# A change to a kernel

A Trainium2 kernel in raw Bass. Each change is traced through the code before it is run; then its result is given, and at the end why.

## The inputs

From the reference program:

~~~python
kernel_name = 'mk_seq_preln_d1_jaxref_r8_1a4e0c'
~~~

The reference program's inputs, by name, type and shape:

~~~text
L0_attn_x: float32 [1, 2048, 128]
L0_attn_W_spin: float32 [128, 128]
L0_attn_b_spin: float32 [128]
L0_attn_W_global: float32 [128, 128]
L0_attn_W_J: float32 [128, 128]
L0_attn_beta: float32 [1]
L0_ffn_w_ln1: float32 [128]
L0_ffn_Wq: float32 [128, 1024]
L0_ffn_Wkva: float32 [128, 48]
L0_ffn_Wkvb: float32 [16, 512]
L0_ffn_Wo: float32 [1024, 128]
L0_ffn_w_ln2: float32 [128]
L0_ffn_Wgate: float32 [128, 8]
L0_ffn_expert_bias: float32 [8]
L0_ffn_Wg: float32 [8, 128, 64]
L0_ffn_Wu: float32 [8, 128, 64]
L0_ffn_Wd: float32 [8, 64, 128]
L0_ffn_sWg: float32 [1, 128, 64]
L0_ffn_sWu: float32 [1, 128, 64]
L0_ffn_sWd: float32 [1, 64, 128]
~~~

## The kernel

This version passes the check below. Parts that the changes do not touch are left out, as marked.

~~~python
from contextlib import ExitStack
import concourse.bass as bass
from concourse import mybir
from concourse.alu_op_type import AluOpType as ALU
F32 = mybir.dt.float32
F32R = mybir.dt.float32r
U32 = mybir.dt.uint32
ACT = mybir.ActivationFunctionType
AX = mybir.AxisListType
P = 128
N = 2048
NB = N // P
GB = 4
NG = NB // GB
BANK = 512
H = 16
HG = 4
LAT = 16
ROPE = 32
NOPE = 32
KD = LAT + ROPE
VW = 32
EXPERT_BLOCKS = ((0, 4), (4, 4), (8, 4), (12, 3), (15, 1))
E = 8
EI = 64
EPS = 1e-5
BIG = 1e30
SCALE_A = 1.0 / float(P) ** 0.5
SCALE_B = 0.125
SLOTS = 16
AV_LAG = 3
Y_LAG = 3
PREP = 50
NM_LEAD = 6
ST_BANKS = (0, 1)
MX_BANKS = (2, 4, 5)
SB, MB = len(ST_BANKS), len(MX_BANKS)
def key_blocks(i):
    return [i] + list(range(i))
EARLY = 8
def plan_layers():
    def project(i):
        return [("xr", i), ("qp", i, 0), ("qp", i, 1)]
    def stack(i):
        return [("tk", i)] + [("tq", i, g) for g in range(4)]
    def maxima(i):
        return [("mx", i, h, c) for h in range(H) for c in range(i // 4 + 1)]
    def experts(t):
        steps = [("hx", t), ("lg", t), ("eg", t, 0), ("lx", t), ("eu", t, 0), ("rt", t), ("eg", t, 1), ("eu", t, 1)]
        steps += [("eg", t, 2), ("eu", t, 2), ("ec", t, 0), ("eg", t, 3), ("eu", t, 3), ("ec", t, 1), ("eg", t, 4), ("eu", t, 4)]
        return steps + [("ec", t, 2), ("ec", t, 3), ("ed", t)]
    early = {}
    for n, steps in ((9, project(0)), (10, project(1) + stack(0)), (11, project(2) + stack(1)), (12, stack(2)), (13, project(3))):
        for m, step in enumerate(steps):
            early[n, EARLY - len(steps) + m] = step
    first, second = maxima(0), maxima(1)
    plan = []
    for n in range(NB // 2):
        plan += [("lf", n)] + first[2 * n:2 * n + 2]
    plan.append(("nm", 0))
    for n in range(NB // 2):
# ... lines 62 to 66 left out
    for i in range(NB):
# ... lines 68 to 82 left out
        for n, (g, j) in enumerate(tiles):
            plan.append(("st", i, g, j))
            if g == 3:
                wait = AV_LAG + (4 if j == i and i > 0 else 0)
                late.append((slot + wait, len(late), ("av", i, j)))
            if n == count - 1:
                for m, kind in enumerate(("yt", "yn", "yo")):
# ... lines 90 to 103 left out
def build(nc, x, w_spin, b_spin, w_global, w_j, beta, w_ln1, w_ln2, w_nope, w_all, w_kv, w_out,
          w_gate, e_bias, w_eg, w_eu, w_ed, w_sd, ident, future, iota, cos, sin, out):
    early, plan = plan_layers()
    empties = {"lt": "dve", "xr": "act", "qp": "act", "tq": "act", "tk": "act", "nm": "act", "yt": "dve", "yn": "act", "yo": "dve",
               "hx": "act", "lg": "dve", "eg": "act", "eu": "dve", "ec": "dve", "ed": "dve"}
    turn, emptied, tally = {}, [], {"act": 0, "dve": 0}
    all_steps = [early[at] for at in sorted(early)] + plan
    max_no, tile_no, av_no = {}, {}, {}
    for step in all_steps:
        if step[0] in empties:
# ... lines 114 to 127 left out
    def av_count(n):
        i, _, j = tile_keys[n]
        return av_no["av", i, j] + 1
    def chunk(i, c):
        k0, k1 = c * BANK, min((c + 1) * BANK, (i + 1) * P)
        return k0, k1, (i * P - k0 if k1 == (i + 1) * P else k1 - k0)
    ctx = ExitStack()
    with ctx:
        def sb(name, shape, dt=F32):
            return ctx.enter_context(nc.sbuf_tensor(name, shape, dt))
        def sem(name):
            return ctx.enter_context(nc.semaphore(name))
        psum = ctx.enter_context(nc.psum_tensor("psum", [P, 8, BANK], F32))
        wsp = sb("wsp", [P, P]); wgl = sb("wgl", [P, P]); wj = sb("wj", [P, P])
        bsp = sb("bsp", [P, 1]); bet = sb("bet", [P, 1]); ln1 = sb("ln1", [P, 1]); ln2 = sb("ln2", [P, 1])
        wall = sb("wall", [P, H + 1, KD]); wkv = sb("wkv", [P, 4, LAT])
# ... lines 144 to 146 left out
        idn = sb("idn", [P, P]); fut = sb("fut", [P, P]); iot = sb("iot", [P, E])
# ... lines 148 to 151 left out
        wnope = staging[:, 0:4 * P].rearrange("p (k c) -> p k c", k=4)
        wout = staging[:, 4 * P:8 * P].rearrange("p (k c) -> p k c", k=4)
        kv_diag = staging[:, 8 * P:8 * P + 4 * HG * LAT].rearrange("p (k c) -> p k c", k=4)
# ... lines 155 to 157 left out
        wvo = sb("wvo", [P, 2, P])
        X = sb("X", [P, NB, P]); X1 = X; Y = sb("Y", [P, NB, P]); YR = sb("YR", [P, NB, P])
# ... lines 160 to 162 left out
        mean_parts = sb("mean_parts", [P, NG]); mean_sum = sb("mean_sum", [P, 1]); mean_b = sb("mean_b", [P, P]); gi = sb("gi", [P, P])
# ... lines 164 to 174 left out
        def take(count):
            nonlocal used
            used += count
            return region[:, used - count:used]
# ... lines 179 to 208 left out
        crec = take(NB)
        comb = take(NB * E).rearrange("p (b e) -> p b e", b=NB)
        tg = take(BANK); gs = take(BANK); ga = take(BANK)
        hT = take(5 * BANK).rearrange("p (k n) -> p k n", k=5)
        comb_b = take(GB * E * EI).rearrange("p (b n) -> p b n", b=GB)
        res = take(BANK)
        x_in = [sem(f"x_in{t}") for t in range(NG)]; w_in = sem("w_in"); w2_in = sem("w2_in")
        const_set = sem("const_set"); k_one_set = sem("k_one_set"); kv_zero = sem("kv_zero"); kv_placed = sem("kv_placed")
        idr_ready = sem("idr_ready"); sd_half = sem("sd_half")
        absorb_filled = sem("absorb_filled"); absorb_ready = sem("absorb_ready")
        x_stats = sem("x_stats"); x_mom = sem("x_mom"); x_var = sem("x_var"); x_rstd = sem("x_rstd"); xn_ready = sem("xn_ready")
        xnT_filled = sem("xnT_filled"); xnT_ready = sem("xnT_ready")
        s_filled = sem("s_filled"); s_ready = sem("s_ready"); st_filled = sem("st_filled"); st_ready = sem("st_ready")
        mean_step = sem("mean_step"); gi_filled = sem("gi_filled"); gi_ready = sem("gi_ready"); sg_ready = sem("sg_ready")
# ... lines 223 to 235 left out
        route = sem("route"); comb_ready = sem("comb_ready"); lexp_ready = sem("lexp_ready")
        ga_done = sem("ga_done")
        out_done = [sem(f"out_done{t}") for t in range(len(EXPERT_BLOCKS))]
        block = ctx.enter_context(nc.Block())
        x_view = x.rearrange("(b p) c -> p b c", p=P)
        out_view = out.rearrange("(b p) c -> p b c", p=P)
        first_loads = [(idn, ident), (wsp, w_spin), (bsp, b_spin), (wgl, w_global), (wj, w_j), (bet, beta)]
        later_loads = [(ln1, w_ln1), (ln2, w_ln2), (wnope, w_nope), (wall, w_all), (wkv, w_kv), (wout, w_out),
                       (wgate, w_gate), (ebias, e_bias), (weg, w_eg), (weu, w_eu), (wed, w_ed), (wsd, w_sd),
                       (fut, future), (iot, iota), (cs, cos), (sn, sin)]
        W1 = 16 * len(first_loads)
        W2 = 16 * len(later_loads)
        def tokens(t):
            return slice(t * BANK, (t + 1) * BANK)
        def group(t):
            return slice(t * GB, (t + 1) * GB)
        def expert_tokens(t):
            first, count = EXPERT_BLOCKS[t]
            return slice(first * P, (first + count) * P)
        def expert_blocks(t):
            first, count = EXPERT_BLOCKS[t]
            return slice(first, first + count)
        def bank4(b):
            return psum[:, b, :].rearrange("p (a c) -> p a c", a=GB)
        def misc(T):
            return psum[:, 7 if T < len(early) else 6 + (T - len(early)) % 2, :]
        def turn_before(T):
            E0 = len(early)
            return T - 1 if 0 < T < E0 else T - 2 if T >= E0 + 2 else None
        def wait_emptied(eng, T):
            who, count = emptied[T]
            eng.wait_ge(act_emptied if who == "act" else dve_emptied, count)
        HALVES = ((0, 1 + H // 2), (1 + H // 2, 1 + H))
        ROUTE_STEPS = 12
        @block.sync
        def _(sp):
            for t in range(NG):
                sp.dma_start(X[:, group(t), :], x_view[:, group(t), :]).then_inc(x_in[t], 16)
                if t == 0:
                    for dst, src in first_loads:
                        sp.dma_start(dst[:], src).then_inc(w_in, 16)
            for dst, src in later_loads:
                sp.dma_start(dst[:], src).then_inc(w2_in, 16)
            for step in plan:
                if step[0] == "nm":
                    i = step[1]
                    wait_emptied(sp, turn[step])
                    sp.dma_start(qT[2 * KD:2 * KD + 1, i % 3, :].bitcast(F32), neg_maxT[:, :].bitcast(F32)).then_inc(max_row_in, 16)
                elif step[0] == "ed":
                    t = step[1]
                    wait_emptied(sp, turn[step])
                    count = EXPERT_BLOCKS[t][1]
                    sp.dma_start(out_view[:, expert_blocks(t), :], res[:, 0:count * P].rearrange("p (b c) -> p b c", b=count)).then_inc(out_done[t], 16)
            for t in range(len(EXPERT_BLOCKS)):
                sp.wait_ge(out_done[t], 16)
        @block.tensor
        def _(pe):
            def transpose(dst, src):
                rows = src.shape[0]
                return nc.tensor.transpose(dst, src, idn[0:rows, 0:rows])
            pe.wait_ge(w_in, W1)
            for t in range(NG):
                pe.wait_ge(xn_ready, GB * (t + 1))
                if t >= 2:
                    pe.wait_ge(xnT_ready, t - 1)
                for u in range(GB):
                    last = transpose(psum[:, 4 + t % 2, u * P:(u + 1) * P], xn[:, GB * t + u, :])
                last.then_inc(xnT_filled, 1)
            for t in range(NG):
                pe.wait_ge(xnT_ready, t + 1)
                if t >= 2:
                    pe.wait_ge(s_ready, t - 1)
                nc.tensor.matmul(psum[:, 6 + t % 2, :], wsp[:], xnT[:, tokens(t)], start=True, stop=True).then_inc(s_filled, 1)
            for t in range(NG):
                pe.wait_ge(s_ready, t + 1)
                if t < 2:
                    pe.wait_ge(xnT_ready, NG)
                else:
                    pe.wait_ge(st_ready, t - 1)
                for u in range(GB):
                    last = transpose(psum[:, 4 + t % 2, u * P:(u + 1) * P], sT[:, (GB * t + u) * P:(GB * t + u + 1) * P])
                last.then_inc(st_filled, 1)
            pe.wait_ge(w2_in, W2)
            pe.wait_ge(kv_placed, 16)
            for k in range(4):
                last = nc.tensor.matmul(psum[:, 0, k * 64:(k + 1) * 64], wnope[:, k, :], kv_diag[:, k, :], start=True, stop=True)
            last.then_inc(absorb_filled, 1)
            for k in range(4):
                last = nc.tensor.matmul(psum[64 * (k % 2):64 * (k % 2) + 64, 1, (k // 2) * P:(k // 2 + 1) * P], kv_diag[:, k, :],
                                        wout[:, k, :], start=True, stop=True)
            last.then_inc(absorb_filled, 1)
            pe.wait_ge(mean_step, 3)
            nc.tensor.matmul(psum[:, 6, 0:P], mean_b[:], wgl[:], start=True, stop=True).then_inc(gi_filled, 1)
            def energy(t):
                pe.wait_ge(s_ready, NG)
                if t >= 2:
                    pe.wait_ge(z_ready, GB * (t - 1))
                elif t == 1:
                    pe.wait_ge(e_ready, 1)
                nc.tensor.matmul(psum[:, 7, :], wj[:], sT[:, tokens(t)], start=True, stop=True).then_inc(e_filled, 1)
            def probs_transposed(n, k):
                pe.wait_ge(exp_done, 2 * n + 1 + k // 2)
                if 4 * n + k >= 2:
                    pe.wait_ge(pT_ready, 4 * n + k - 1)
                for m in range(4):
                    last = transpose(psum[:, 4 + k % 2, m * P:(m + 1) * P], prob[:, n % 2, (4 * k + m) * P:(4 * k + m + 1) * P])
                last.then_inc(pT_filled, 1)
            def local_field(t, m0, m1):
                pe.wait_ge(pT_ready, 16 * (t + 1))
                if t == 0 and m0 == 0:
                    pe.wait_ge(gi_ready, 1)
                if 1 <= t < NG - 1 and m0 == 0:
                    pe.wait_ge(oT_ready, t)
                for m in range(m0, m1):
                    last = nc.tensor.matmul(psum[:, 6 if t < NG - 1 else 3, :], s_tok[:, m, :], probT[:, t % 2, m, :],
                                            start=(m == 0), stop=(m == NB - 1))
                if m1 == NB:
                    last.then_inc(o_filled, 1)
            def local_field_by_tokens(t, dst):
                pe.wait_ge(oT_ready, t + 1)
                if t < NG - 1:
                    pe.wait_ge(e_ready, t + 2)
                for u in range(GB):
                    last = transpose(dst[:, u * P:(u + 1) * P], oT[:, u * P:(u + 1) * P])
                last.then_inc(ot_filled if t < NG - 1 else filled, 1)
            def follow(step):
                kind, i = step[0], step[1] if len(step) > 1 else None
                T = turn.get(step)
# ... lines 364 to 372 left out
                elif kind == "qp":
                    h0, h1 = HALVES[step[2]]
                    wait_emptied(pe, turn["xr", i])
                    nc.tensor.matmul(misc(T)[:, 0:(h1 - h0) * KD], xrT[:, i % 2, :], wall[:, h0:h1, :], start=True, stop=True).then_inc(filled, 1)
                elif kind == "tk":
                    pe.wait_ge(q_split, i + 1)
# ... lines 379 to 446 left out
                elif kind == "lg":
                    first, count = EXPERT_BLOCKS[i]
                    wait_emptied(pe, turn["hx", i])
                    for u in range(count):
                        last = nc.tensor.matmul(misc(T)[:, u * E:(u + 1) * E], xfT[:, (first + u) * P:(first + u + 1) * P], wgate[:], start=True, stop=True)
                    last.then_inc(filled, 1)
                elif kind in ("eg", "eu"):
                    k, width = step[2], EXPERT_BLOCKS[i][1] * P
                    rows, es = (P, slice(2 * k, 2 * k + 2)) if k < 4 else (EI, slice(E, E + 1))
                    nc.tensor.matmul(misc(T)[0:rows, 0:width], (weg if kind == "eg" else weu)[:, es, :], xfT[:, expert_tokens(i)],
                                     start=True, stop=True).then_inc(filled, 1)
                elif kind == "ec":
                    k = step[2]
# ... lines 460 to 463 left out
                elif kind == "ed":
                    wait_emptied(pe, turn["ec", i, 3])
                    pe.wait_ge(sd_half, 2)
                    for u in range(EXPERT_BLOCKS[i][1]):
                        for k in range(5):
                            rows = P if k < 4 else EI
                            last = nc.tensor.matmul(misc(T)[:, u * P:(u + 1) * P], hT[0:rows, k, u * P:(u + 1) * P],
                                                    wed[:, k, :] if k < 4 else wsd[:], start=(k == 0), stop=(k == 4))
                    last.then_inc(filled, 1)
            pe.wait_ge(st_ready, NG)
            pe.wait_ge(s_ready, NG)
            pe.wait_ge(idr_ready, 1)
            energy(0)
            for t in range(NG):
                for u in range(GB):
                    n = GB * t + u
                    pe.wait_ge(e_ready, t + 1)
                    if n == 0:
                        pe.wait_ge(absorb_ready, 2)
                    for half in range(2):
                        if n >= 1:
                            pe.wait_ge(exp_done, 2 * n - 1 + half)
                        for c in (2 * half, 2 * half + 1):
                            last = nc.tensor.matmul(psum[:, c, :], eT[:, t % 2, u * P:(u + 1) * P], sT[:, tokens(c)], start=True, stop=True)
                        last.then_inc(sc_filled, 1)
                    for m in range(EARLY):
                        if m < 4 and n >= 1:
                            probs_transposed(n - 1, m)
                        if m >= 4 and t >= 1:
                            local_field(t - 1, 4 * u + m - 4, 4 * u + m - 3)
                        if (n, m) in early:
                            if turn.get(early[n, m]) == 0 or t == NG - 1:
                                pe.wait_ge(e_ready, t + 1)
                            follow(early[n, m])
                            early_turn = turn[early[n, m]]
                    if t == 0 and u == 2:
                        energy(1)
                    if t >= 1 and u == 3:
                        if t >= 2:
                            wait_emptied(pe, early_turn)
                        local_field_by_tokens(t - 1, psum[:, 7, :])
                        if t < NG - 1:
                            energy(t + 1)
            for k in range(4):
                probs_transposed(NB - 1, k)
            pe.wait_ge(exp_done, 2 * NB)
            pe.wait_ge(pT_ready, 4 * NB)
            pe.wait_ge(oT_ready, NG - 1)
            pe.wait_ge(z_ready, GB * (NG - 1))
            pe.wait_ge(const_set, 3)
            pe.wait_ge(k_one_set, 1)
            for step in plan:
                follow(step)
        @block.scalar
        def _(act):
            act.wait_ge(w_in, W1)
            for t in range(NG):
                act.wait_ge(xnT_filled, t + 1)
                nc.scalar.copy(xnT[:, tokens(t)], psum[:, 4 + t % 2, :]).then_inc(xnT_ready, 1)
            for t in range(NG):
                act.wait_ge(s_filled, t + 1)
                nc.scalar.activation(sT[:, tokens(t)], psum[:, 6 + t % 2, :], ACT.Identity, bias=bsp[:],
                                     accum_out=mean_parts[:, t:t + 1]).then_inc(s_ready, 1)
            act.wait_ge(w2_in, W2)
            act.wait_ge(absorb_filled, 1)
            nc.scalar.copy(wall[:, 1:H + 1, 0:LAT], psum[:, 0, 0:H * LAT].rearrange("p (h r) -> p h r", h=H)).then_inc(absorb_ready, 1)
            act.wait_ge(absorb_filled, 2)
            nc.scalar.copy(wvo[:], psum[:, 1, 0:2 * P].rearrange("p (k c) -> p k c", k=2)).then_inc(absorb_ready, 1)
            def energy(t):
                act.wait_ge(e_filled, t + 1)
                nc.scalar.mul(eT[:, t % 2, :], psum[:, 7, :], SCALE_A).then_inc(e_ready, 1)
            def probs_transposed(n, k):
                t, u = n // GB, n % GB
                if u == 0 and k == 0 and t >= 2:
                    act.wait_ge(o_filled, t - 1)
                act.wait_ge(pT_filled, 4 * n + k + 1)
                nc.scalar.copy(probT[:, t % 2, 4 * k:4 * k + 4, u * P:(u + 1) * P], bank4(4 + k % 2)).then_inc(pT_ready, 1)
            def field_tanh(t):
                wait_emptied(act, turn["lt",]) if t == NG - 1 else act.wait_ge(z_ready, GB * (t + 1))
                if t >= 1:
                    act.wait_ge(x1_ready, t)
                nc.scalar.activation(th[:], z[:], ACT.Tanh, scale=bet[:]).then_inc(th_ready, 1)
            def follow(step):
                kind, i = step[0], step[1] if len(step) > 1 else None
                T = turn.get(step)
                if T is not None and emptied[T][0] == "act":
                    act.wait_ge(filled, T + 1)
                if kind == "lh":
                    field_tanh(NG - 1)
                elif kind == "xr":
                    nc.scalar.activation(xrT[:, i % 2, :], misc(T)[:, 0:P], ACT.Copy, scale=ln1[:]).then_inc(act_emptied, 1)
                elif kind == "qp":
                    h0, h1 = HALVES[step[2]]
                    if i >= 1:
                        act.wait_ge(q_high, 4 * (i - 1) + 2 * step[2] + 2)
                    nc.scalar.copy(raw[:, h0:h1, :], misc(T)[:, 0:(h1 - h0) * KD].rearrange("p (h d) -> p h d", d=KD)).then_inc(act_emptied, 1)
                elif kind == "tk":
                    nc.scalar.copy(kT[0:2 * KD, 0, i * P:(i + 1) * P], misc(T)[0:2 * KD, 0:P])
                    nc.scalar.copy(kT[0:2 * KD, 1, i * P:(i + 1) * P], misc(T)[0:2 * KD, P:2 * P]).then_inc(act_emptied, 1)
                elif kind == "tq":
                    g = step[2]
                    nc.scalar.copy(qT[0:2 * KD, i % 3, g * BANK:(g + 1) * BANK], misc(T)[0:2 * KD, :]).then_inc(act_emptied, 1)
                elif kind == "nm":
                    if i >= 1:
                        act.wait_ge(max_row_in, 16 * i)
                    nc.scalar.copy(neg_maxT[:, :], misc(T)[0:H, 0:P]).then_inc(act_emptied, 1)
                elif kind == "st":
                    n = tile_no[step[1:]]
                    act.wait_ge(tile_filled, n + 1)
                    if n >= SLOTS:
                        act.wait_ge(av_done, av_count(n - SLOTS))
                    nc.scalar.activation(pb[:, n % SLOTS, :], psum[:, ST_BANKS[n % SB], :], ACT.Exp, scale=SCALE_B).then_inc(tile_exp, 1)
                elif kind == "av" and step[2] == av_order[i][-1]:
                    act.wait_ge(av_done, av_no[step] + 1)
                    if i >= 1:
                        act.wait_ge(filled, turn["yt", i - 1] + 1)
                    nc.scalar.copy(acc_s, psum[:, 3, :]).then_inc(acc_emptied, 1)
                elif kind == "yn":
                    nc.scalar.copy(yT[:], misc(T)[:, 0:2 * P].rearrange("p (k c) -> p k c", k=2)).then_inc(act_emptied, 1)
                elif kind == "hx":
                    nc.scalar.activation(xfT[:, expert_tokens(i)], misc(T)[:, 0:EXPERT_BLOCKS[i][1] * P], ACT.Copy, scale=ln2[:]).then_inc(act_emptied, 1)
                elif kind == "lx":
                    g = expert_blocks(i)
                    act.wait_ge(route, ROUTE_STEPS * i + 2)
                    nc.scalar.activation(pe_[:, g, :], lshift[:, g, :], ACT.Exp).then_inc(lexp_ready, 1)
                elif kind == "eg":
                    rows, width = P if step[2] < 4 else EI, EXPERT_BLOCKS[i][1] * P
                    if 5 * i + step[2] >= 1:
                        act.wait_ge(ga_done, 5 * i + step[2])
                    nc.scalar.activation(tg[0:rows, 0:width], misc(T)[0:rows, 0:width], ACT.Tanh, scale=0.5)
                    nc.scalar.copy(gs[0:rows, 0:width], misc(T)[0:rows, 0:width]).then_inc(act_emptied, 1)
            energy(0)
            for t in range(NG):
                for u in range(GB):
                    n = GB * t + u
                    for m in range(4):
                        if n >= 1:
                            probs_transposed(n - 1, m)
                        if (n, m) in early:
                            follow(early[n, m])
                    act.wait_ge(bias_ready, n + 1)
                    for half in range(2):
                        nc.scalar.activation(prob[:, n % 2, half * N // 2:(half + 1) * N // 2], psum[:, 2 * half:2 * half + 2, :], ACT.Exp,
                                             bias=nbias[:, n:n + 1], accum_out=rsum2[:, n, half:half + 1]).then_inc(exp_done, 1)
                    for m in range(4, EARLY):
                        if (n, m) in early:
                            follow(early[n, m])
                    if t == 0 and u == 2:
                        energy(1)
                    if t >= 1 and u == 3:
                        field_tanh(t - 1)
                        if t < NG - 1:
                            energy(t + 1)
            for k in range(4):
                probs_transposed(NB - 1, k)
            for step in plan:
                follow(step)
        @block.vector
        def _(dve):
            nc.vector.memset(kT[2 * KD:2 * KD + 1, 0, :].bitcast(F32), 1.0).then_inc(k_one_set, 1)
            for t in range(NG + 1):
                if t < NG:
                    dve.wait_ge(x_in[t], 16)
                    for b in range(GB * t, GB * t + GB):
                        nc.vector.bn_stats(stats[:, b, :], X[:, b, :]).then_inc(x_stats, 1)
# ... lines 629 to 631 left out
                if t >= 1:
                    dve.wait_ge(x_rstd, t)
                    dve.wait_ge(x_mom, GB * t)
                    for b in range(GB * t - GB, GB * t):
                        nc.vector.tensor_scalar(xn[:, b, :], X[:, b, :], mom[:, b, 0:1], rstd[:, b:b + 1], ALU.subtract, ALU.mult).then_inc(xn_ready, 1)
            dve.wait_ge(w2_in, W2)
            dve.wait_ge(kv_zero, 1)
            for k in range(4):
                for m in range(HG):
                    nc.vector.tensor_copy(kv_diag[NOPE * m:NOPE * m + NOPE, k, LAT * m:LAT * m + LAT],
                                          wkv[NOPE * m:NOPE * m + NOPE, k, :]).then_inc(kv_placed, 1)
            dve.wait_ge(w_in, W1)
            nc.vector.tensor_copy(idr[:], idn[:]).then_inc(idr_ready, 1)
            nc.vector.tensor_scalar(wed[:], wed[:], 0.5, None, ALU.mult).then_inc(sd_half, 1)
            nc.vector.tensor_scalar(wsd[:], wsd[:], 0.5, None, ALU.mult).then_inc(sd_half, 1)
            for t in range(NG):
                dve.wait_ge(st_filled, t + 1)
                nc.vector.tensor_copy(s_tok[:, group(t), :], bank4(4 + t % 2)).then_inc(st_ready, 1)
            dve.wait_ge(s_ready, NG)
            nc.vector.tensor_reduce(mean_sum[:], mean_parts[:], AX.X, ALU.add).then_inc(mean_step, 1)
            dve.wait_ge(mean_step, 1)
            nc.vector.tensor_scalar(mean_sum[:], mean_sum[:], 1.0 / N, None, ALU.mult).then_inc(mean_step, 1)
            dve.wait_ge(mean_step, 2)
            nc.vector.tensor_copy(mean_b[:], mean_sum[:].to_broadcast([P, P])).then_inc(mean_step, 1)
            dve.wait_ge(gi_filled, 1)
            nc.vector.tensor_copy(gi[:], psum[:, 6, 0:P]).then_inc(gi_ready, 1)
            def field_sums(t):
                dve.wait_ge(o_filled, t + 1)
                if t >= 1:
                    dve.wait_ge(ot_filled, t)
                nc.vector.tensor_copy(oT, psum[:, 6 if t < NG - 1 else 3, :]).then_inc(oT_ready, 1)
            def field(t, by_tokens):
                dve.wait_ge(exp_done, 2 * GB * (t + 1))
                nc.vector.tensor_reduce(rsum[:, group(t)], rsum2[:, group(t), :], AX.X, ALU.add).then_inc(rden_ready, 1)
                dve.wait_ge(rden_ready, 2 * t + 1)
                nc.vector.reciprocal(rden[:, group(t)], rsum[:, group(t)]).then_inc(rden_ready, 1)
                dve.wait_ge(rden_ready, 2 * t + 2)
                dve.wait_ge(sg_ready, NG)
                if t >= 1:
                    dve.wait_ge(th_ready, t)
                for u in range(GB):
                    b = GB * t + u
                    last = nc.vector.scalar_tensor_tensor(z[:, u * P:(u + 1) * P], by_tokens[:, u * P:(u + 1) * P], rden[:, b:b + 1],
                                                          sg[:, b, :], ALU.mult, ALU.add)
                    if t < NG - 1 or u < GB - 1:
                        last.then_inc(z_ready, 1)
                return last
            def norm1(t):
                dve.wait_ge(x1_ready, t + 1)
                for b in range(GB * t, GB * t + GB):
                    nc.vector.bn_stats(stats1[:, b, :], X1[:, b, :]).then_inc(y_stats, 1)
                for b in range(GB * t, GB * t + GB):
                    dve.wait_ge(y_stats, b + 1)
                    nc.vector.bn_aggr(mom1[:, b, :], stats1[:, b, :]).then_inc(y_mom, 1)
                dve.wait_ge(y_pool, 5 * t + 2)
                dve.wait_ge(y_mom, GB * (t + 1))
                for b in range(GB * t, GB * t + GB):
                    nc.vector.tensor_scalar(Y[:, b, :], X1[:, b, :], mom1[:, b, 0:1], rs1[:, b:b + 1], ALU.subtract, ALU.mult).then_inc(y_ready, 1)
            for n in range(NB):
                t, u = n // GB, n % GB
                for half in range(2):
                    dve.wait_ge(sc_filled, 2 * n + half + 1)
                    nc.vector.tensor_reduce(hmax[:, n, half:half + 1], psum[:, 2 * half:2 * half + 2, :], AX.XY, ALU.max).then_inc(max_found, 1)
                dve.wait_ge(max_found, 2 * n + 2)
                nc.vector.tensor_scalar(nbias[:, n:n + 1], hmax[:, n, 0:1], hmax[:, n, 1:2], -1.0, ALU.max, ALU.mult).then_inc(bias_ready, 1)
                if t >= 1 and u == 3:
                    field_sums(t - 1)
                    dve.wait_ge(ot_filled, t)
                    field(t - 1, psum[:, 7, :])
                if t >= 2 and u == 0:
                    norm1(t - 2)
            norm1(NG - 2)
            route_steps = []
            def route_step(ins):
                ins.then_inc(route, 1)
                route_steps.append(ins)
                dve.wait_ge(route, len(route_steps))
            mask_marks = []
            for step in plan:
                kind, i = step[0], step[1] if len(step) > 1 else None
                T = turn.get(step)
                if kind == "lf" and i == NB - 1:
                    field_sums(NG - 1)
                elif kind == "lt":
                    dve.wait_ge(filled, T + 1)
                    field(NG - 1, misc(T)).then_inc(dve_emptied, 1)
                elif kind == "ln":
                    norm1(NG - 1)
# ... lines 720 to 814 left out
        def _(pool):
# ... lines 816 to 829 left out
            def norm1(t):
                g = group(t)
                pool.wait_ge(th_ready, t + 1)
                nc.gpsimd.tensor_tensor(X1[:, g, :], X[:, g, :], th[:].rearrange("p (b c) -> p b c", b=GB), ALU.add).then_inc(x1_ready, 1)
                pool.wait_ge(y_mom, GB * (t + 1))
                nc.gpsimd.tensor_scalar(ve1[:, g], mom1[:, g, 1], EPS, None, ALU.add).then_inc(y_pool, 1)
                pool.wait_ge(y_pool, 5 * t + 1)
                nc.gpsimd.tensor_tensor(rs1[:, g], ve1[:, g], half_neg[:, 0:GB], ALU.pow).then_inc(y_pool, 1)
                pool.wait_ge(y_pool, 5 * t + 2)
                nc.gpsimd.tensor_tensor(sq1[:, g], rs1[:, g], rs1[:, g], ALU.mult).then_inc(y_pool, 1)
                pool.wait_ge(y_pool, 5 * t + 3)
                nc.gpsimd.tensor_tensor(ms1[:, g], sq1[:, g], mom1[:, g, 1], ALU.mult).then_inc(y_pool, 1)
                pool.wait_ge(y_pool, 5 * t + 4)
                nc.gpsimd.tensor_scalar(me1[:, g], ms1[:, g], EPS, None, ALU.add).then_inc(y_pool, 1)
                pool.wait_ge(y_pool, 5 * t + 5)
                nc.gpsimd.tensor_tensor(rr1[:, g], me1[:, g], half_neg[:, 0:GB], ALU.pow).then_inc(y_rms, 1)
                pool.wait_ge(y_rms, t + 1)
                pool.wait_ge(y_ready, GB * (t + 1))
                for b in range(GB * t, GB * t + GB):
                    nc.gpsimd.tensor_scalar(YR[:, b, :], Y[:, b, :], rr1[:, b:b + 1], None, ALU.mult).then_inc(yr_ready, 1)
            def follow(step):
                kind, i = step[0], step[1] if len(step) > 1 else None
                if kind == "ln":
                    norm1(NG - 1)
                elif kind == "qp":
                    mid = LAT + ROPE // 2
                    h0, h1 = HALVES[step[2]]
                    done = 2 * i + step[2]
                    part, turned = raw[:, h0:h1, :], rot[:, h0:h1, :]
                    high, low = qs[:, h0:h1, 0, :], qs[:, h0:h1, 1, :]
                    table = lambda values: values.to_broadcast([P, h1 - h0, values.shape[2]])
                    wait_emptied(pool, turn[step])
                    if i >= 1:
                        pool.wait_ge(filled, turn["tq", i - 1, 2 * step[2] + 1] + 1)
                    nc.gpsimd.tensor_tensor(turned[:, :, 0:ROPE // 2], part[:, :, mid:KD], table(sn[:, i:i + 1, 0:ROPE // 2]), ALU.mult).then_inc(rotated, 1)
                    nc.gpsimd.tensor_tensor(turned[:, :, ROPE // 2:ROPE], part[:, :, LAT:mid], table(sn[:, i:i + 1, ROPE // 2:ROPE]), ALU.mult).then_inc(rotated, 1)
                    pool.wait_ge(rotated, 4 * done + 2)
                    nc.gpsimd.tensor_tensor(part[:, :, LAT:KD], part[:, :, LAT:KD], table(cs[:, i:i + 1, :]), ALU.mult).then_inc(rotated, 1)
                    pool.wait_ge(rotated, 4 * done + 3)
                    nc.gpsimd.tensor_tensor(part[:, :, LAT:KD], part[:, :, LAT:KD], turned, ALU.add).then_inc(rotated, 1)
                    pool.wait_ge(rotated, 4 * done + 4)
                    nc.gpsimd.tensor_scalar(high, part, 1.0, None, ALU.mult).then_inc(q_high, 1)
                    pool.wait_ge(q_high, 2 * done + 1)
                    if h0 == 0:
                        nc.gpsimd.tensor_copy(val[:, i, 0:LAT], part[:, 0, 0:LAT])
                    nc.gpsimd.tensor_tensor(low, part, high.bitcast(F32), ALU.subtract).then_inc(q_high, 1)
                    pool.wait_ge(q_high, 2 * done + 2)
                    if h0 == 0:
                        nc.gpsimd.tensor_scalar(ks[:, :, 0, :], qs[:, 0, :, :].bitcast(F32), 1.0, None, ALU.mult)
                        nc.gpsimd.tensor_scalar(ks[:, :, 1, :], qs[:, 0, :, :].bitcast(F32), 1.0, None, ALU.mult).then_inc(q_split, 1)
                elif kind == "st" and step[3] == i:
                    g = step[2]
                    n = tile_no[i, g, i]
                    pool.wait_ge(tile_exp, n + 1)
                    tile = pb[:, n % SLOTS, :].rearrange("p (h q) -> p h q", h=HG)
                    nc.gpsimd.affine_select(out=tile, in_=tile, compare_op=ALU.is_ge, fill=0.0, base=0,
                                            pattern=[[0, HG], [1, P]], channel_multiplier=-1).then_inc(tile_masked, 1)
                elif kind == "yo" and i + 1 in [first + count for first, count in EXPERT_BLOCKS]:
                    t = [first + count for first, count in EXPERT_BLOCKS].index(i + 1)
                    g = expert_blocks(t)
                    pool.wait_ge(h_mom, i + 1)
                    nc.gpsimd.tensor_tensor(ms2[:, g], mom2[:, g, 0], mom2[:, g, 0], ALU.mult).then_inc(h_pool, 1)
                    pool.wait_ge(h_pool, 4 * t + 1)
                    nc.gpsimd.tensor_tensor(ms2[:, g], ms2[:, g], mom2[:, g, 1], ALU.add).then_inc(h_pool, 1)
                    pool.wait_ge(h_pool, 4 * t + 2)
                    nc.gpsimd.tensor_scalar(ms2[:, g], ms2[:, g], EPS, None, ALU.add).then_inc(h_pool, 1)
                    pool.wait_ge(h_pool, 4 * t + 3)
                    nc.gpsimd.tensor_tensor(r2[:, g], ms2[:, g], half_neg[:, g], ALU.pow).then_inc(h_pool, 1)
                    pool.wait_ge(h_pool, 4 * t + 4)
                    for b in range(EXPERT_BLOCKS[t][0], i + 1):
                        nc.gpsimd.tensor_scalar(xn2[:, b, :], hid[:, b, :], r2[:, b:b + 1], None, ALU.mult).then_inc(xn2_ready, 1)
                    nc.gpsimd.tensor_tensor(x1h[:, g, :], X1[:, g, :], hid[:, g, :], ALU.add).then_inc(x1h_ready, 1)
                elif kind == "rt":
                    g, count = expert_blocks(i), EXPERT_BLOCKS[i][1]
                    pool.wait_ge(route, ROUTE_STEPS * (i + 1))
                    if i >= 1:
                        pool.wait_ge(filled, turn["ec", i - 1, 3] + 1)
                    wide = comb_b[:, 0:count, :].rearrange("p b (e n) -> p (b e) n", e=E)
                    narrow = comb[:, g, :].rearrange("p b e -> p (b e)").unsqueeze(2).to_broadcast([P, count * E, EI])
                    nc.gpsimd.tensor_copy(wide, narrow).then_inc(comb_ready, 1)
            for n in range(2 * GB, NB):
                if n % GB == 0:
                    norm1(n // GB - 2)
                for m in range(EARLY):
                    if (n, m) in early:
                        follow(early[n, m])
            norm1(NG - 2)
            for step in plan:
                follow(step)
_OUT = [((1, 2048, 128), "float32")]
def kernel(**inputs):
# ... lines 921 to 958 left out
    for name, v in arrays.items():
        v = _np.ascontiguousarray(v)
        maps[f"in_{name}"] = v
        args.append(nc.dram_tensor(f"in_{name}", v.shape, _mybir.dt.from_np(v.dtype), kind="ExternalInput").ap())
    args.append(nc.dram_tensor("out_0", (N, P), _mybir.dt.float32, kind="ExternalOutput").ap())
# ... lines 964 to 967 left out
~~~

## The check

Each version is built for the chip and then run in the instruction-level simulator with its race detector on. The run must end, and the outputs must be finite and agree with the reference within bounds. A version can fail by a data race, a semaphore race, a deadlock, NaN or inf, wrong values, a read of memory that it has not written, or a refusal by the build. The simulator fills memory that was never written with NaN and refuses most reads of bytes that still belong to an earlier tile.

## Change 1, to the kernel above

~~~diff
--- before.py
+++ after.py
@@ -50,9 +50,9 @@
         steps += [("eg", t, 2), ("eu", t, 2), ("ec", t, 0), ("eg", t, 3), ("eu", t, 3), ("ec", t, 1), ("eg", t, 4), ("eu", t, 4)]
         return steps + [("ec", t, 2), ("ec", t, 3), ("ed", t)]
     early = {}
-    for n, steps in ((9, project(0)), (10, project(1) + stack(0)), (11, project(2) + stack(1)), (12, stack(2)), (13, project(3))):
+    for n, steps in ((10, project(0)), (11, project(1) + stack(0)), (12, project(2) + stack(1)), (13, project(3) + stack(2))):
         for m, step in enumerate(steps):
-            early[n, EARLY - len(steps) + m] = step
+            early[n, m] = step
     first, second = maxima(0), maxima(1)
     plan = []
     for n in range(NB // 2):
@@ -212,7 +212,7 @@
         hT = take(5 * BANK).rearrange("p (k n) -> p k n", k=5)
         comb_b = take(GB * E * EI).rearrange("p (b n) -> p b n", b=GB)
         res = take(BANK)
-        x_in = [sem(f"x_in{t}") for t in range(NG)]; w_in = sem("w_in"); w2_in = sem("w2_in")
+        x_in = [sem(f"x_in{t}") for t in range(NG)]; idn_in = sem("idn_in"); w_in = sem("w_in"); w2_in = sem("w2_in")
         const_set = sem("const_set"); k_one_set = sem("k_one_set"); kv_zero = sem("kv_zero"); kv_placed = sem("kv_placed")
         idr_ready = sem("idr_ready"); sd_half = sem("sd_half")
         absorb_filled = sem("absorb_filled"); absorb_ready = sem("absorb_ready")
@@ -239,7 +239,7 @@
         block = ctx.enter_context(nc.Block())
         x_view = x.rearrange("(b p) c -> p b c", p=P)
         out_view = out.rearrange("(b p) c -> p b c", p=P)
-        first_loads = [(idn, ident), (wsp, w_spin), (bsp, b_spin), (wgl, w_global), (wj, w_j), (bet, beta)]
+        first_loads = [(wsp, w_spin), (bsp, b_spin), (wgl, w_global), (wj, w_j), (bet, beta)]
         later_loads = [(ln1, w_ln1), (ln2, w_ln2), (wnope, w_nope), (wall, w_all), (wkv, w_kv), (wout, w_out),
                        (wgate, w_gate), (ebias, e_bias), (weg, w_eg), (weu, w_eu), (wed, w_ed), (wsd, w_sd),
                        (fut, future), (iot, iota), (cs, cos), (sn, sin)]
@@ -272,8 +272,9 @@
             for t in range(NG):
                 sp.dma_start(X[:, group(t), :], x_view[:, group(t), :]).then_inc(x_in[t], 16)
                 if t == 0:
-                    for dst, src in first_loads:
-                        sp.dma_start(dst[:], src).then_inc(w_in, 16)
+                    sp.dma_start(idn[:], ident).then_inc(idn_in, 16)
+            for dst, src in first_loads:
+                sp.dma_start(dst[:], src).then_inc(w_in, 16)
             for dst, src in later_loads:
                 sp.dma_start(dst[:], src).then_inc(w2_in, 16)
             for step in plan:
@@ -293,7 +294,7 @@
             def transpose(dst, src):
                 rows = src.shape[0]
                 return nc.tensor.transpose(dst, src, idn[0:rows, 0:rows])
-            pe.wait_ge(w_in, W1)
+            pe.wait_ge(idn_in, 16)
             for t in range(NG):
                 pe.wait_ge(xn_ready, GB * (t + 1))
                 if t >= 2:
@@ -301,12 +302,13 @@
                 for u in range(GB):
                     last = transpose(psum[:, 4 + t % 2, u * P:(u + 1) * P], xn[:, GB * t + u, :])
                 last.then_inc(xnT_filled, 1)
+            pe.wait_ge(w_in, W1)
             for t in range(NG):
                 pe.wait_ge(xnT_ready, t + 1)
                 if t >= 2:
                     pe.wait_ge(s_ready, t - 1)
                 nc.tensor.matmul(psum[:, 6 + t % 2, :], wsp[:], xnT[:, tokens(t)], start=True, stop=True).then_inc(s_filled, 1)
-            for t in range(NG):
+            def spins_by_tokens(t):
                 pe.wait_ge(s_ready, t + 1)
                 if t < 2:
                     pe.wait_ge(xnT_ready, NG)
@@ -315,23 +317,25 @@
                 for u in range(GB):
                     last = transpose(psum[:, 4 + t % 2, u * P:(u + 1) * P], sT[:, (GB * t + u) * P:(GB * t + u + 1) * P])
                 last.then_inc(st_filled, 1)
-            pe.wait_ge(w2_in, W2)
-            pe.wait_ge(kv_placed, 16)
-            for k in range(4):
-                last = nc.tensor.matmul(psum[:, 0, k * 64:(k + 1) * 64], wnope[:, k, :], kv_diag[:, k, :], start=True, stop=True)
-            last.then_inc(absorb_filled, 1)
-            for k in range(4):
-                last = nc.tensor.matmul(psum[64 * (k % 2):64 * (k % 2) + 64, 1, (k // 2) * P:(k // 2 + 1) * P], kv_diag[:, k, :],
-                                        wout[:, k, :], start=True, stop=True)
-            last.then_inc(absorb_filled, 1)
-            pe.wait_ge(mean_step, 3)
-            nc.tensor.matmul(psum[:, 6, 0:P], mean_b[:], wgl[:], start=True, stop=True).then_inc(gi_filled, 1)
+            def absorb():
+                pe.wait_ge(w2_in, W2)
+                pe.wait_ge(kv_placed, 16)
+                for k in range(4):
+                    last = nc.tensor.matmul(psum[:, 6, k * 64:(k + 1) * 64], wnope[:, k, :], kv_diag[:, k, :], start=True, stop=True)
+                last.then_inc(absorb_filled, 1)
+                for k in range(4):
+                    c = BANK // 2 + (k // 2) * P
+                    last = nc.tensor.matmul(psum[64 * (k % 2):64 * (k % 2) + 64, 6, c:c + P], kv_diag[:, k, :],
+                                            wout[:, k, :], start=True, stop=True)
+                last.then_inc(absorb_filled, 1)
+            def global_field():
+                pe.wait_ge(mean_step, 3)
+                pe.wait_ge(absorb_ready, 2)
+                nc.tensor.matmul(psum[:, 6, 0:P], mean_b[:], wgl[:], start=True, stop=True).then_inc(gi_filled, 1)
             def energy(t):
                 pe.wait_ge(s_ready, NG)
-                if t >= 2:
-                    pe.wait_ge(z_ready, GB * (t - 1))
-                elif t == 1:
-                    pe.wait_ge(e_ready, 1)
+                if t >= 1:
+                    pe.wait_ge(e_ready, t)
                 nc.tensor.matmul(psum[:, 7, :], wj[:], sT[:, tokens(t)], start=True, stop=True).then_inc(e_filled, 1)
             def probs_transposed(n, k):
                 pe.wait_ge(exp_done, 2 * n + 1 + k // 2)
@@ -345,7 +349,7 @@
                 if t == 0 and m0 == 0:
                     pe.wait_ge(gi_ready, 1)
                 if 1 <= t < NG - 1 and m0 == 0:
-                    pe.wait_ge(oT_ready, t)
+                    pe.wait_ge(z_ready, GB * t)
                 for m in range(m0, m1):
                     last = nc.tensor.matmul(psum[:, 6 if t < NG - 1 else 3, :], s_tok[:, m, :], probT[:, t % 2, m, :],
                                             start=(m == 0), stop=(m == NB - 1))
@@ -353,8 +357,6 @@
                     last.then_inc(o_filled, 1)
             def local_field_by_tokens(t, dst):
                 pe.wait_ge(oT_ready, t + 1)
-                if t < NG - 1:
-                    pe.wait_ge(e_ready, t + 2)
                 for u in range(GB):
                     last = transpose(dst[:, u * P:(u + 1) * P], oT[:, u * P:(u + 1) * P])
                 last.then_inc(ot_filled if t < NG - 1 else filled, 1)
@@ -470,42 +472,43 @@
                             last = nc.tensor.matmul(misc(T)[:, u * P:(u + 1) * P], hT[0:rows, k, u * P:(u + 1) * P],
                                                     wed[:, k, :] if k < 4 else wsd[:], start=(k == 0), stop=(k == 4))
                     last.then_inc(filled, 1)
-            pe.wait_ge(st_ready, NG)
-            pe.wait_ge(s_ready, NG)
-            pe.wait_ge(idr_ready, 1)
             energy(0)
+            spins_by_tokens(0)
+            spins_by_tokens(1)
             for t in range(NG):
                 for u in range(GB):
                     n = GB * t + u
                     pe.wait_ge(e_ready, t + 1)
-                    if n == 0:
-                        pe.wait_ge(absorb_ready, 2)
                     for half in range(2):
                         if n >= 1:
                             pe.wait_ge(exp_done, 2 * n - 1 + half)
                         for c in (2 * half, 2 * half + 1):
                             last = nc.tensor.matmul(psum[:, c, :], eT[:, t % 2, u * P:(u + 1) * P], sT[:, tokens(c)], start=True, stop=True)
                         last.then_inc(sc_filled, 1)
+                    if n == 0:
+                        spins_by_tokens(2)
+                        spins_by_tokens(3)
+                        absorb()
+                        pe.wait_ge(st_ready, NG)
+                        pe.wait_ge(idr_ready, 1)
+                    if n == 1:
+                        global_field()
+                    if u == 1 and t < NG - 1:
+                        energy(t + 1)
+                    if t >= 2 and u == 0:
+                        local_field_by_tokens(t - 2, psum[:, 6, :])
                     for m in range(EARLY):
                         if m < 4 and n >= 1:
                             probs_transposed(n - 1, m)
                         if m >= 4 and t >= 1:
                             local_field(t - 1, 4 * u + m - 4, 4 * u + m - 3)
                         if (n, m) in early:
-                            if turn.get(early[n, m]) == 0 or t == NG - 1:
-                                pe.wait_ge(e_ready, t + 1)
+                            pe.wait_ge(e_ready, NG)
                             follow(early[n, m])
-                            early_turn = turn[early[n, m]]
-                    if t == 0 and u == 2:
-                        energy(1)
-                    if t >= 1 and u == 3:
-                        if t >= 2:
-                            wait_emptied(pe, early_turn)
-                        local_field_by_tokens(t - 1, psum[:, 7, :])
-                        if t < NG - 1:
-                            energy(t + 1)
             for k in range(4):
                 probs_transposed(NB - 1, k)
+                if k == 1:
+                    local_field_by_tokens(NG - 2, psum[:, 6, :])
             pe.wait_ge(exp_done, 2 * NB)
             pe.wait_ge(pT_ready, 4 * NB)
             pe.wait_ge(oT_ready, NG - 1)
@@ -524,11 +527,11 @@
                 act.wait_ge(s_filled, t + 1)
                 nc.scalar.activation(sT[:, tokens(t)], psum[:, 6 + t % 2, :], ACT.Identity, bias=bsp[:],
                                      accum_out=mean_parts[:, t:t + 1]).then_inc(s_ready, 1)
-            act.wait_ge(w2_in, W2)
-            act.wait_ge(absorb_filled, 1)
-            nc.scalar.copy(wall[:, 1:H + 1, 0:LAT], psum[:, 0, 0:H * LAT].rearrange("p (h r) -> p h r", h=H)).then_inc(absorb_ready, 1)
-            act.wait_ge(absorb_filled, 2)
-            nc.scalar.copy(wvo[:], psum[:, 1, 0:2 * P].rearrange("p (k c) -> p k c", k=2)).then_inc(absorb_ready, 1)
+            def absorb():
+                act.wait_ge(w2_in, W2)
+                act.wait_ge(absorb_filled, 2)
+                nc.scalar.copy(wall[:, 1:H + 1, 0:LAT], psum[:, 6, 0:H * LAT].rearrange("p (h r) -> p h r", h=H)).then_inc(absorb_ready, 1)
+                nc.scalar.copy(wvo[:], psum[:, 6, BANK // 2:BANK].rearrange("p (k c) -> p k c", k=2)).then_inc(absorb_ready, 1)
             def energy(t):
                 act.wait_ge(e_filled, t + 1)
                 nc.scalar.mul(eT[:, t % 2, :], psum[:, 7, :], SCALE_A).then_inc(e_ready, 1)
@@ -594,8 +597,13 @@
                     nc.scalar.copy(gs[0:rows, 0:width], misc(T)[0:rows, 0:width]).then_inc(act_emptied, 1)
             energy(0)
             for t in range(NG):
+                act.wait_ge(st_filled, t + 1)
+                nc.scalar.copy(s_tok[:, group(t), :], bank4(4 + t % 2)).then_inc(st_ready, 1)
+            for t in range(NG):
                 for u in range(GB):
                     n = GB * t + u
+                    if u == 1 and t < NG - 1:
+                        energy(t + 1)
                     for m in range(4):
                         if n >= 1:
                             probs_transposed(n - 1, m)
@@ -608,14 +616,13 @@
                     for m in range(4, EARLY):
                         if (n, m) in early:
                             follow(early[n, m])
-                    if t == 0 and u == 2:
-                        energy(1)
-                    if t >= 1 and u == 3:
-                        field_tanh(t - 1)
-                        if t < NG - 1:
-                            energy(t + 1)
+                    if n == 0:
+                        absorb()
+                    if t >= 2 and u == 0:
+                        field_tanh(t - 2)
             for k in range(4):
                 probs_transposed(NB - 1, k)
+            field_tanh(NG - 2)
             for step in plan:
                 follow(step)
         @block.vector
@@ -644,17 +651,13 @@
             nc.vector.tensor_copy(idr[:], idn[:]).then_inc(idr_ready, 1)
             nc.vector.tensor_scalar(wed[:], wed[:], 0.5, None, ALU.mult).then_inc(sd_half, 1)
             nc.vector.tensor_scalar(wsd[:], wsd[:], 0.5, None, ALU.mult).then_inc(sd_half, 1)
-            for t in range(NG):
-                dve.wait_ge(st_filled, t + 1)
-                nc.vector.tensor_copy(s_tok[:, group(t), :], bank4(4 + t % 2)).then_inc(st_ready, 1)
-            dve.wait_ge(s_ready, NG)
-            nc.vector.tensor_reduce(mean_sum[:], mean_parts[:], AX.X, ALU.add).then_inc(mean_step, 1)
-            dve.wait_ge(mean_step, 1)
-            nc.vector.tensor_scalar(mean_sum[:], mean_sum[:], 1.0 / N, None, ALU.mult).then_inc(mean_step, 1)
-            dve.wait_ge(mean_step, 2)
-            nc.vector.tensor_copy(mean_b[:], mean_sum[:].to_broadcast([P, P])).then_inc(mean_step, 1)
-            dve.wait_ge(gi_filled, 1)
-            nc.vector.tensor_copy(gi[:], psum[:, 6, 0:P]).then_inc(gi_ready, 1)
+            def mean_of_s():
+                dve.wait_ge(s_ready, NG)
+                nc.vector.tensor_reduce(mean_sum[:], mean_parts[:], AX.X, ALU.add).then_inc(mean_step, 1)
+                dve.wait_ge(mean_step, 1)
+                nc.vector.tensor_scalar(mean_sum[:], mean_sum[:], 1.0 / N, None, ALU.mult).then_inc(mean_step, 1)
+                dve.wait_ge(mean_step, 2)
+                nc.vector.tensor_copy(mean_b[:], mean_sum[:].to_broadcast([P, P])).then_inc(mean_step, 1)
             def field_sums(t):
                 dve.wait_ge(o_filled, t + 1)
                 if t >= 1:
@@ -694,12 +697,20 @@
                     nc.vector.tensor_reduce(hmax[:, n, half:half + 1], psum[:, 2 * half:2 * half + 2, :], AX.XY, ALU.max).then_inc(max_found, 1)
                 dve.wait_ge(max_found, 2 * n + 2)
                 nc.vector.tensor_scalar(nbias[:, n:n + 1], hmax[:, n, 0:1], hmax[:, n, 1:2], -1.0, ALU.max, ALU.mult).then_inc(bias_ready, 1)
+                if n == 0:
+                    mean_of_s()
+                if n == 1:
+                    dve.wait_ge(gi_filled, 1)
+                    nc.vector.tensor_copy(gi[:], psum[:, 6, 0:P]).then_inc(gi_ready, 1)
                 if t >= 1 and u == 3:
                     field_sums(t - 1)
-                    dve.wait_ge(ot_filled, t)
-                    field(t - 1, psum[:, 7, :])
                 if t >= 2 and u == 0:
+                    dve.wait_ge(ot_filled, t - 1)
+                    field(t - 2, psum[:, 6, :])
+                if t >= 2 and u == 1:
                     norm1(t - 2)
+            dve.wait_ge(ot_filled, NG - 1)
+            field(NG - 2, psum[:, 6, :])
             norm1(NG - 2)
             route_steps = []
             def route_step(ins):
@@ -908,7 +919,7 @@
                     narrow = comb[:, g, :].rearrange("p b e -> p (b e)").unsqueeze(2).to_broadcast([P, count * E, EI])
                     nc.gpsimd.tensor_copy(wide, narrow).then_inc(comb_ready, 1)
             for n in range(2 * GB, NB):
-                if n % GB == 0:
+                if n % GB == 1:
                     norm1(n // GB - 2)
                 for m in range(EARLY):
                     if (n, m) in early:
~~~

### Trace

1. Hunks in order.
- `early`: rounds 10–13, slots start at m=0; order in round 13 is project(3), then stack(2).
- New semaphore `idn_in`; `idn` leaves `first_loads`, so W1 = 80.
- SP: `idn` on `idn_in`; `first_loads` follow all x loads.
- PE: first wait `idn_in`; `w_in` before the `wsp` matmuls; `spins_by_tokens` (banks 4/5), `absorb` and `global_field` (bank 6) become functions.
- `energy` waits `e_ready >= t` (bank 7); `local_field` waits `z_ready >= 4t`; the `e_ready` wait of `local_field_by_tokens` goes, and its target becomes bank 6.
- PE main loop reordered; early steps wait `e_ready >= 4`.
- ACT: `absorb` from bank 6; takes the `s_tok` copies; `energy(t+1)` at u==1; `field_tanh(t-2)` at u==0.
- DVE: `mean_of_s` at n=0, `gi` at n=1, `field` from bank 6 at n=8, 12 and after the loop; `norm1` at n=9, 13.
- Pool: `norm1` at n=9, 13.

2. Who reads `idn`, and under which wait? PE's `transpose` waits `idn_in >= 16`, which closes it. DVE keeps `dve.wait_ge(w_in, W1)` followed by `nc.vector.tensor_copy(idr[:], idn[:])`. `w_in` no longer counts the `idn` load. DVE's earlier waits on printed lines: `x_in[t]`, `x_rstd`, `x_mom`, `w2_in`, `kv_zero`, `w_in`. None is `idn_in`. The next DVE wait that depends on PE is `sc_filled`, after the copy. `x_rstd` and `kv_zero` are incremented in lines left out (pool 816–829); the diff adds no `idn_in` wait there, since the name is new and its only wait is on PE. They precede `xn_ready`, which PE's first work waits on, so `x_rstd` cannot derive from PE. `kv_zero` precedes `kv_placed`, and nothing printed ties it to PE.

3. Do the later DMAs on the SP queue cover it? `w_in` and `w2_in` come from DMAs issued after the `idn` load. The Trainium skill, "DMA: Bandwidth & Descriptors", states that completion is not first-in-first-out per issuing engine, and that only a DMA's full semaphore count, not an intermediate value, says all its data landed. It also states that each engine's semaphore write lands after that engine's earlier writes, so on the chip a later 128-partition load such as `wsp` practically covers `idn`; that is a hardware property and not a wait on the `idn` DMA. By semaphores, the DMA write of `idn` and the DVE read of `idn` have no edge. This is a race in the setup phase, present on every schedule.

4. Startup for deadlock. PE: `energy(0)` waits `s_ready >= 4`; spins 0, 1; `e_ready >= 1`; scores half 0, 1; spins 2 needs `st_ready >= 1`, spins 3 `st_ready >= 2`. ACT: `energy(0)`, then four `s_tok` copies waiting `st_filled` 1..4; all reachable. ACT n=0: `bias_ready >= 1` from DVE, two exps, `absorb`. PE `absorb` needs `kv_placed` 16, set by DVE before its loop. PE n=1: scores wait `exp_done` 1, 2; `global_field` waits `mean_step` 3 (DVE n=0) and `absorb_ready` 2 (ACT n=0); `energy(1)`; ACT n=1 begins with `energy(1)`, waiting `e_filled >= 2`, supplied. No cycle.

5. Bank 6 early users. s matmul t=2 is read by ACT (`s_ready` 3); `absorb` follows `energy(0)`'s `s_ready >= 4`. `absorb` columns 0–255 and 256–511; each matmul has start and stop, data is kept when bits clear, and ACT waits `absorb_filled >= 2` before reading. `global_field` waits `absorb_ready >= 2`; `local_field(0)` waits `gi_ready`. Bank 0 no longer needs the removed `absorb_ready` wait. Ordered throughout.

6. Bank 6 in the loop. `local_field(0)` runs n=4..7; DVE `field_sums(0)` at n=7; PE n=8 transposes after `oT_ready >= 1`; DVE n=8 `field(0)` after `ot_filled >= 1`; `local_field(1)` at n=8, m=4 waits `z_ready >= 4`. t=1 likewise: n=12, `oT_ready` 2, `ot_filled` 2, `z_ready` 8. t=2: `field_sums(2)` at n=15, transposes after the loop at k=1, `z_ready >= 12` before the plan reuses `misc` banks. `oT` overwrite waits `ot_filled >= t`. Counts agree.

7. `eT` double buffer. `energy(t+1)` at n=4t+1 writes slot (t+1)%2, last read by scores of group t-1; `e_filled` fires on a later matmul, and the Trainium skill, "PSUM — Partial Sum Buffer", states matmuls complete in program order. Bank 7: `e_ready >= t` orders the overwrite. Safe.

8. Early steps in bank 7 wait `e_ready >= 4`. `energy(3)` is at n=9 on PE and ACT, early steps start at n=10, so the wait is met. `xr` 0 needs `yr_ready`: ACT `field_tanh(0)` at n=8 after its exps, Pool `norm1(0)` at n=9 before early steps at 10, DVE `norm1(0)` at n=9 waits `x1_ready` 1. Blocks 0–3 lie in group 0. Lengths 3, 8, 8, 8 fit `EARLY` = 8.

9. Early steps now at m<4 come before ACT's exps of round n. PE order: scores n, probs(n-1,0), early m=0, and so on; ACT has the same interleave. At n=12 PE's `local_field(2)` at m=4 waits `z_ready` 8 from DVE `field(1)`, needing `th_ready` 1 (n=8) and `exp_done` 16; independent of ACT's n=12. ACT `field_tanh(1)` at end of n=12 waits `z_ready` 8, `x1_ready` 1. Pool `norm1(1)` at n=13 waits `th_ready` 2, then `y_mom` 8 from DVE n=13, which needs `sc_filled` 28; PE reaches scores 13 after round 12's early steps, whose Pool parts precede `norm1(1)`. No cycle on printed lines.

10. Round 13 swaps order: `qp` 3 before stack(2). Pool `qp` 3, half 0 waits `filled >= turn["tq", 2, 1] + 1`; is that step behind `qp` 3 half 1 on PE? PE order: xr3, qp3.0, qp3.1, tk2, tq2.0... ACT `qp` 3.1 waits `q_high >= 4*2+2+2 = 12`, from block 2, met. Rounds 11 and 12: project(1) precedes stack(0), as in the old round 10, so Pool `qp` 1 waits on `tq` 0; `tk` 0 waits `q_split` 1 from `qp` 0. The PE `tq` lines and `turn` construction are left out; the printed waits form no cycle.

11. ACT's added `s_tok` copy reads PSUM banks 4/5 and writes SBUF, legal; PE waits `st_ready >= 4` before `probs_transposed(0, 0)` reuses bank 4. DVE reads banks 0–3 meanwhile, different banks.

12. Weighing. The bank and count changes close. The open item is the DVE read of `idn` behind `w_in` only, with its load moved to `idn_in`; it comes in setup, before any main-loop step. The forecast is a data race on `idn`. A pass would need the detector to credit later same-queue DMAs as ordering.

Verdict before the run: it fails with a data race (chance of passing: 17 in 100).

### Result

The version passed the check.

## Why change 1 passed

A near version failed with a data race:

~~~text
PsumBankConflict: PSUM bank conflict (core 0): Activation READ(psum) and the earlier PE WRITE(psum) both use PSUM bank 6, partitions 0-31, and nothing orders them: the earlier instruction is PE instruction #48 and engine Activation is only synchronized with PE instructions through #45.
Prior Instruction I-200 :  PE Matmult out=[dt.float32@psum_set+3456:[[4096, 64], [1, 128]]] in=[dt.float32@staging_set+768:[[1616, 128], [1, 128]], dt.float32@staging_set+1152:[[1616, 128], [1, 64]]] start_tensor_calc=True stop_tensor_calc=True tile_size=(128, 64) tile_position=(0, 0) 
[cut]
~~~

From that version to this one:

~~~diff
--- before.py
+++ after.py
@@ -530,7 +530,6 @@
             def absorb():
                 act.wait_ge(w2_in, W2)
-                act.wait_ge(absorb_filled, 1)
+                act.wait_ge(absorb_filled, 2)
                 nc.scalar.copy(wall[:, 1:H + 1, 0:LAT], psum[:, 6, 0:H * LAT].rearrange("p (h r) -> p h r", h=H)).then_inc(absorb_ready, 1)
-                act.wait_ge(absorb_filled, 2)
                 nc.scalar.copy(wvo[:], psum[:, 6, BANK // 2:BANK].rearrange("p (k c) -> p k c", k=2)).then_inc(absorb_ready, 1)
             def energy(t):
~~~

The easiest place to break is `absorb`, which now packs two matmul groups into bank 6: columns 0–255 and, from `c = BANK // 2 + (k // 2) * P`, columns 256–511. In the kernel before the change `act.wait_ge(absorb_filled, 1)` sufficed, because the first copy read bank 0 while PE wrote bank 1.

The near version kept that wait with one bank. The prior instruction I-200 writes `psum_set+3456`, which is 6·512 + 384, with inputs `staging_set+1152` (1024 + 2·64, `kv_diag[:, 2, :]`) and `staging_set+768` (512 + 2·128, `wout[:, 2, :]`): the k = 2 matmul of the second group. The Activation read is the copy into `wall`. Counted from 1, PE issues 41 instructions before `absorb`, so #45 is the last matmul of the first group, which raises `absorb_filled` to 1, and #48 is k = 2 of the second group; the copy into `wvo` already waited for 2. The Trainium skill, "PSUM — Partial Sum Buffer", states that two engines on one bank and quadrant collide even at disjoint columns. `act.wait_ge(absorb_filled, 2)` ahead of both copies prevents this.

The other risk is DVE reading `idn` behind `w_in`. The run reported no race there. The DMA page cited in step 3 supplies an order: an engine's semaphore write lands after its earlier writes, and the 128-partition `idn` and `wsp` loads both use all 16 engines. That ordering on a chip is not run.

The trace in hindsight. Step 3 went wrong. It noted that "a later 128-partition load such as `wsp` practically covers `idn`", then dismissed it: "that is a hardware property and not a wait on the `idn` DMA". It assumed that only a wait on `idn_in` counts as ordering, which the run did not bear out, and called the race "present on every schedule". Step 12 carried this into its false forecast of a data race on `idn`.

The printed code showed the cover: `idn` and `wsp` are both `[P, P]`, both are issued by `sp.dma_start`, `idn` goes first, and `dve.wait_ge(w_in, W1)` takes the full 80, including the increments of all 16 engines for `wsp`. The non-FIFO warning that step 3 cited concerns a later DMA on fewer engines. How the detector credits this order is not printed.

Step 2 also has a slip: "They precede `xn_ready`" holds for `x_rstd` only; the `kv_zero` wait comes after the `xn_ready` increments. Step 5 closed the bank 6 risk correctly, and the counts of steps 4–11 recount.

To carry over. When two matmul groups are moved into one PSUM bank and quadrant, check that the first reader waits for the last write of both groups there, not only for its own columns, or that the later write waits for that reader. When a load moves to its own semaphore and a reader keeps the old one, check whether a later load from the same queue, on all the same DMA engines, is waited on in full before forecasting a race.
